# A change to a kernel

A Trainium2 kernel in raw Bass. Each change is traced through the code before it is run; then its result is given, and at the end why.

## The inputs

From the reference program:

~~~python
kernel_name = 'mk_lm_tower_d1_tok_ids1024_r4_3bb9a3'
~~~

The reference program's inputs, by name, type and shape:

~~~text
x: int32 [8, 256]
L0_tok_emb: float32 [7500, 256]
L0_tok_attn_w: float32 [4, 4, 256, 256]
L0_tok_attn_b: float32 [4, 4, 256]
L0_tok_ln_a: float32 [4, 2, 256]
L0_tok_ln_b: float32 [4, 2, 256]
L0_tok_w1: float32 [4, 256, 1024]
L0_tok_b1: float32 [4, 1024]
L0_tok_w2: float32 [4, 1024, 256]
L0_tok_b2: float32 [4, 256]
L0_tok_norm_a: float32 [256]
L0_tok_norm_b: float32 [256]
L0_attn_gamma: float32 [256]
L0_attn_w_qkv: float32 [256, 3072]
L0_attn_w_out: float32 [1024, 256]
L0_attn_pm_k: float32 [16, 16, 64]
L0_attn_pm_v: float32 [16, 16, 64]
L0_ffn_gate_w: float32 [256, 16]
L0_ffn_gate_b: float32 [16]
L0_ffn_ew1: float32 [16, 256, 512]
L0_ffn_ew3: float32 [16, 256, 512]
L0_ffn_ew2: float32 [16, 512, 256]
L0_ffn_sw1: float32 [2, 256, 512]
L0_ffn_sw3: float32 [2, 256, 512]
L0_ffn_sw2: float32 [2, 512, 256]
~~~

## The kernel

This version passes the check below. Parts that the changes do not touch are left out, as marked.

~~~python
import concourse.bass as bass
from concourse import mybir
from contextlib import ExitStack
import numpy as np
F32 = mybir.dt.float32
I32 = mybir.dt.int32
U32 = mybir.dt.uint32
ALU = mybir.AluOpType
ACT = mybir.ActivationFunctionType
AX = mybir.AxisListType
P = 128
B, S, D = 8, 256, 256
NT = S // P
KD = D // P
PAIRS = B // 2
L, H, DK, F, V = 4, 16, 16, 1024, 7500
# ... lines 17 to 31 left out
R_BV, R_BO, R_B2 = 0, 1, 2
class Tally:
# ... lines 34 to 38 left out
    def up(self, ins, by=1):
        ins.then_inc(self.sem, by)
        self.n += by
    def wait(self, eng, n=None, t=None):
        base = self.base if t is None else t * self.per
        eng.wait_ge(self.sem, base + self.credit + (self.n if n is None else n))
    def whole(self):
        assert self.n == self.per, (self.sem, self.n, self.per)
class SecondNorm:
    def __init__(self, sb, sem):
# ... lines 49 to 56 left out
        self.s_var, self.s_sd, self.s_yn = sem("w_var_ready"), sem("w_sd_ready"), sem("w_yn_ready")
    def root(self, nc, pool, expo, s, second):
        a = s % 2
        pool.wait_ge(self.s_var, 2 * s + second + 1)
        if second:
# ... lines 62 to 65 left out
    def step(self, nc, dve, chain, held, h, normab, s, n):
        a = s % 2
        def stats_into(mvs):
            chain.wait(dve)
# ... lines 70 to 73 left out
            chain.wait(dve)
# ... lines 75 to 80 left out
        if n == 1:
            dve.wait_ge(self.s_sd, 2 * s + 1)
            chain.up(nc.vector.tensor_scalar(self.den[a][:], self.sd[a][:], float((D / (D - 1)) ** 0.5), TOK_EPS, ALU.mult, ALU.add))
            chain.wait(dve)
            chain.up(nc.vector.reciprocal(self.rstd[a][:], self.den[a][:]))
            chain.wait(dve)
# ... lines 87 to 90 left out
        if n == 2:
            chain.wait(dve)
            chain.up(nc.vector.tensor_tensor(h[:, s], h[:, s], normab[:, 0:1, :].to_broadcast((P, NT, D)), ALU.mult))
            chain.wait(dve)
            chain.up(nc.vector.tensor_tensor(h[:, s], h[:, s], normab[:, 1:2, :].to_broadcast((P, NT, D)), ALU.add))
        if n == 3:
            chain.up(stats_into(self.mv2))
            chain.wait(dve)
            chain.up(nc.vector.tensor_scalar(self.den[a][:], self.mv2[a][:, :, 1], LN_EPS, RMS_EPS, ALU.add, ALU.mult))
            chain.wait(dve)
            nc.vector.tensor_tensor(self.den[a][:], self.den[a][:], self.mv2[a][:, :, 1], ALU.add).then_inc(self.s_var, 1)
        if n == 4:
# ... lines 103 to 106 left out
            last.then_inc(self.s_yn, 1)
def embed_and_encoder(nc, io, h, ident, weights, wqkv, wout, norm, normab, gamma, pmk, w_yT, w_qT0, w_kT0):
    JOBS = L * B
    GROUPS = 4
    ctx = ExitStack()
    with ctx:
        sb = lambda name, shape, dt=F32: ctx.enter_context(nc.sbuf_tensor(name, shape, dt))
        pb = lambda name, shape: ctx.enter_context(nc.psum_tensor(name, shape, F32))
        sem = lambda name: ctx.enter_context(nc.semaphore(name))
# ... lines 116 to 135 left out
        yT = [sb(f"yT{k}", [P, KD, S]) for k in (1, 2)]
# ... lines 137 to 141 left out
        rinv = sb("rinv", [P, NT * H])
        probs = [sb(f"probs{i}", [P, 2, S]) for i in range(8)]
        pts = [sb(f"pts{i}", [P, 2, NT, P]) for i in range(8)]
        rb = sb("rb", [P, NT, H, DK])
        rT = sb("rT", [P, KD, S])
        oT = sb("oT", [P, KD, S])
        aT = sb("aT", [P, FT, S])
        scratch = sb("scratch", [P, 9])
        bank = [pb(f"bank{i}", [P, 512]) for i in range(8)]
        order = []
        SECOND = {(JOBS, 0): [("w", "yT", 0), ("w", "q", 0)], (JOBS, 1): [("w", "q", 1), ("w", "q", 2)], (JOBS, 2): [("w", "q", 3)],
                  (JOBS + 1, 0): [("w", "k", 0)], (JOBS + 1, 1): [("w", "k", 1), ("w", "k", 2), ("w", "k", 3)]}
        def use(u, b):
            if 0 <= u[0] < JOBS:
                order.append((u, b))
        use((0, "yT"), 4), use((0, "q"), 7), use((0, "k"), 5)
        for j in range(JOBS + 2):
# ... lines 159 to 177 stand in the diff
        s_const = sem("s_const")
        s_w2, s_w2c = sem("s_w2"), sem("s_w2c")
        s_rest = sem("s_rest")
        s_idx = sem("s_idx")
        s_gather = [sem(f"s_gather{s}") for s in range(B)]
        s_h = sem("s_h")
        s_w = [sem(f"s_w{i}") for i in range(2)]
        s_wf = [sem(f"s_wf{i}") for i in range(2)]
        s_full = [sem(f"s_full{i}") for i in range(8)]
        s_free = [sem(f"s_free{i}") for i in range(8)]
        s_max, s_rb, s_half, s_step = sem("max_ready"), sem("rb_ready"), sem("half_ready"), sem("dve_step")
        s_yn, s_var, s_sd = ([sem(f"{n}{k}_ready") for k in (1, 2)] for n in ("yn", "var", "sd"))
        NLOAD = 3
        def acquire(pe, u):
            b, n = place[u]
            pe.wait_ge(s_free[b], n + 1)
            return bank[b]
# ... lines 195 to 205 left out
        real = lambda j: 0 <= j < JOBS
# ... lines 207 to 209 left out
        def _(sp):
# ... lines 211 to 221 left out
            for l in range(1, L):
                if l >= 2:
                    evacuated(sp, ((l - 1) * B - 1, "down", 1))
# ... lines 225 to 234 left out
        def _(pool):
# ... lines 236 to 258 left out
            for j in range(JOBS + 1):
                if real(j + 1) and j > 0:
                    root(1, j + 1)
                if j == JOBS - 4:
                    norm.root(nc, pool, expo, 0, 0)
                if j == JOBS - 2:
                    norm.root(nc, pool, expo, 1, 1)
                if real(j - 1):
                    root(2, j - 1)
                if j == JOBS - 4:
                    norm.root(nc, pool, expo, 0, 1)
                if j == JOBS - 3:
                    norm.root(nc, pool, expo, 1, 0)
        @block.tensor
        def _(pe):
# ... lines 274 to 282 left out
            def y_T(j):
                if real(j):
                    transposed((j, "yT"), yn[0], s_yn[0], j + 1)
            def y2_T(j):
                if real(j):
                    transposed((j, "y2T"), yn[1], s_yn[1], j + 1)
            def r_T(j):
                if real(j):
                    transposed((j, "rT"), rb[:].rearrange("p i n d -> p i (n d)"), s_rb, j + 1)
            def feature_major(j, name, n):
                if not real(j):
                    return
                if name == "q":
                    evacuated(pe, (j, "yT"))
                    if j % B == 0:
                        pe.wait_ge(s_w[buf(j)], 16 * NLOAD * (j // (2 * B) + 1))
                g = acquire(pe, (j, name))
                for m in range(KD):
                    for k in range(KD):
                        last = pe.matmul(g[:, m * S:(m + 1) * S], wqkvo[buf(j)][:, n, k, m * P:(m + 1) * P],
                                         yT[0][:, k, :], start=(k == 0), stop=(k == KD - 1))
                filled(last, (j, name))
# ... lines 305 to 311 left out
            def values(j):
                if j == 0:
                    pe.wait_ge(s_rest, 32)
                if real(j):
                    token_major(j, "v", yT[0], 2)
            def project_out(j):
                if real(j):
                    evacuated(pe, (j, "o"))
                    token_major(j, "wo", oT, 3)
            def scores(j, c):
                if not real(j):
# ... lines 323 to 335 left out
            def turn_probs(j, c, n):
                if not real(j):
                    return
                g = acquire(pe, (j, "pt", 4 * c + n))
                evacuated(pe, (j, "S", 4 * c + n))
                p = probs[(4 * c + n) % 8]
                for x in range(2):
                    for kb in range(NT):
                        last = pe.transpose(g[:, (NT * x + kb) * P:(NT * x + kb + 1) * P], p[:, x, kb * P:(kb + 1) * P], ident[:])
                filled(last, (j, "pt", 4 * c + n))
            def pv(j, c):
                if not real(j):
                    return
                if c == 0:
                    acquire(pe, (j, "o"))
                    evacuated(pe, (j, "v"))
                for n in (2, 3):
                    evacuated(pe, (j, "pt", 4 * c + n))
                qt, ch = c // 2, c % 2
                for x in range(2):
                    for kb in range(NT):
                        for n in range(4):
                            out = bank[6][32 * n:32 * n + 32, ch * S + qt * P:ch * S + (qt + 1) * P]
                            last = pe.matmul(out, v[j % 2][:, kb, 4 * ch + n, x, :], pts[(4 * c + n) % 8][:, x, kb, :],
                                             start=(x == 0 and kb == 0), stop=(x == 1 and kb == NT - 1))
                if c == GROUPS - 1:
                    filled(last, (j, "o"))
            def ffn_up(j, i):
                if not real(j):
                    return
                if i == 0:
                    evacuated(pe, (j, "y2T"))
                    if j % B == 0:
                        pe.wait_ge(s_wf[buf(j)], 16 * (j // (2 * B) + 1))
                g = acquire(pe, (j, "up", i))
                for m in range(2):
                    f = 2 * i + m
                    for k in range(KD):
                        last = pe.matmul(g[:, m * S:(m + 1) * S], w1[buf(j)][:, k, f * P:(f + 1) * P],
                                         yT[1][:, k, :], start=(k == 0), stop=(k == KD - 1))
                filled(last, (j, "up", i))
            def ffn_down(j, i):
                if not real(j):
                    return
                if i == 0:
                    for n in (0, 2, 3):
                        evacuated(pe, (j, "up", n))
                g = acquire(pe, (j, "down", i))
                for f in range(FT):
                    last = pe.matmul(g[:, 0:D], aT[:, f, i * P:(i + 1) * P], w2[buf(j)][:, f, :],
                                     start=(f == 0), stop=(f == FT - 1))
                filled(last, (j, "down", i))
            def second(u):
                _, n, i = u
                g = acquire(pe, u)
                if n == "yT":
                    pe.wait_ge(norm.s_yn, 1)
                    for k in range(KD):
                        for i in range(NT):
                            last = pe.transpose(g[:, k * S + i * P:k * S + i * P + P], norm.yn[:, i, k * P:(k + 1) * P], ident[:])
                    return filled(last, u)
                if n == "q" and i == 0:
                    pe.wait_ge(s_w2, 32)
                    evacuated(pe, ("w", "yT", 0))
                for x in range(2):
                    m = "qk".index(n) * CT + 2 * i + x
                    for k in range(KD):
                        last = pe.matmul(g[:, x * S:(x + 1) * S], wqkv[:, k, m * P:(m + 1) * P],
                                         w_yT[:, k, :], start=(k == 0), stop=(k == KD - 1))
                filled(last, u)
            y_T(0)
            feature_major(0, "q", 0)
            feature_major(0, "k", 1)
# ... lines 409 to 450 stand in the diff
                if not real(j):
                    return
                if name == "yT" and j % B == 0:
                    act.wait_ge(s_w[buf(j)], 16 * NLOAD * (j // (2 * B) + 1))
                g = take(act, (j, name))
                for k in range(KD):
                    last = nc.scalar.activation(yT[ln][:, k, :], g[:, k * S:(k + 1) * S], ACT.Identity,
                                                scale=cols[buf(j)][:, C_LNA + 2 * ln + k:C_LNA + 2 * ln + k + 1],
                                                bias=cols[buf(j)][:, C_LNB + 2 * ln + k:C_LNB + 2 * ln + k + 1])
                release(last, (j, name))
            def exps(j, c, n):
                if not real(j):
                    return
                u = 4 * c + n
                act.wait_ge(s_max, 16 * j + u + 1)
                g = bank[place[j, "S", u][0]]
                for x in range(2):
                    col = (c // 2) * H + 8 * (c % 2) + 2 * n + x
                    last = nc.scalar.activation(probs[u % 8][:, x, :], g[:, x * S:(x + 1) * S], ACT.Exp,
                                                bias=nmax[j % 2][:, col:col + 1], accum_out=rsum[j % 2][:, col:col + 1])
                release(last, (j, "S", u))
            def copy_pt(j, c, n):
                if not real(j):
                    return
                u = (j, "pt", 4 * c + n)
                g = take(act, u)
                release(nc.scalar.activation(pts[(4 * c + n) % 8][:], g[:].rearrange("p (x k s) -> p x k s", x=2, k=NT), ACT.Copy), u)
            def r_out(j):
                if not real(j):
                    return
                g = take(act, (j, "rT"))
                release(nc.scalar.activation(rT[:], g[:], ACT.Copy), (j, "rT"))
            def relu(j, i):
                if not real(j):
                    return
                g = take(act, (j, "up", i))
                for m in range(2):
                    f = 2 * i + m
                    last = nc.scalar.activation(aT[:, f, :], g[:, m * S:(m + 1) * S], ACT.Relu,
                                                bias=cols[buf(j)][:, C_B1 + f:C_B1 + f + 1])
                release(last, (j, "up", i))
            def k_out(j):
                if not real(j):
                    return
                g = take(act, (j, "k"))
                for m in range(KD):
                    last = nc.scalar.activation(kT[j % 2][:, m, :], g[:, m * S:(m + 1) * S], ACT.Identity,
                                                bias=cols[buf(j)][:, C_BK + m:C_BK + m + 1])
                release(last, (j, "k"))
            def second_out(u):
                _, n, i = u
                if n == "k":
                    return
                g = take(act, u)
                if n == "yT":
                    act.wait_ge(s_w2c, 48)
                    for k in range(KD):
                        last = nc.scalar.activation(w_yT[:, k, :], g[:, k * S:(k + 1) * S], ACT.Copy, scale=gamma[:, k:k + 1])
                else:
                    last = nc.scalar.activation(w_qT0[:, 2 * i:2 * i + 2, :], g[:].rearrange("p (x s) -> p x s", x=2),
                                                ACT.Copy, scale=float(DH2 ** -0.5))
                release(last, u)
            act.wait_ge(s_half, 1)
            nc.scalar.activation(warm[:], half[:, 0:1], ACT.Exp)
            y_out(0, "yT", 0)
            k_out(0)
# ... lines 517 to 544 stand in the diff
                nc.vector.memset(scratch[:, i:i + 1], 0.0).then_inc(s_free[i], 1)
            dve.wait_ge(s_idx, 16)
            step = Tally(s_step, 0)
            step.up(nc.vector.tensor_copy(idxf[:], idx[:]))
            step.wait(dve)
            step.up(nc.vector.tensor_scalar(idxn[:], idxf[:], 0.0, float(V), ALU.is_lt, ALU.mult))
            step.wait(dve)
            step.up(nc.vector.tensor_tensor(idxf[:], idxf[:], idxn[:], ALU.add))
            step.wait(dve)
            step.up(nc.vector.tensor_scalar(idxn[:], idxf[:], 0.0, float(V - 1), ALU.max, ALU.min))
            step.wait(dve)
            nc.vector.tensor_copy(idxu[:], idxn[:]).then_inc(s_idx, 1)
            for x in range(2):
                step.up(nc.vector.memset(v[x][:], 0.0))
            dve.wait_ge(s_const, 32)
            def after_held():
                step.wait(dve)
                step.up(nc.vector.memset(scratch[:, 8:], 0.0))
            def positions(s):
                dve.wait_ge(s_gather[s], 16 * NT)
                step.up(nc.vector.tensor_tensor(h[:, s], h[:, s], pe_sb[:], ALU.add))
            def stats_of(k, j):
                if not real(j):
# ... lines 568 to 573 left out
                step.up(last)
# ... lines 575 to 578 left out
            def normalise(k, j):
                if not real(j):
                    return
                dve.wait_ge(s_sd[k - 1], j + 1)
                step.up(nc.vector.tensor_scalar(den[k - 1][:], sd[k - 1][:], float((D / (D - 1)) ** 0.5), TOK_EPS, ALU.mult, ALU.add))
                step.wait(dve)
                step.up(nc.vector.reciprocal(rstd[k - 1][:], den[k - 1][:]))
                step.wait(dve)
                for i in range(NT):
                    last = nc.vector.tensor_scalar(yn[k - 1][:, i, :], h[:, j % B, i, :], mv[k - 1][:, i, 0:1],
                                                   rstd[k - 1][:, i:i + 1], ALU.subtract, ALU.mult)
                last.then_inc(s_yn[k - 1], 1)
            def q_out(j):
                if not real(j):
# ... lines 593 to 602 left out
            def v_out(j):
                if not real(j):
# ... lines 605 to 615 left out
            def row_max(j, c, n):
                if not real(j):
                    return
                g = take(dve, (j, "S", 4 * c + n))
                col = (c // 2) * H + 8 * (c % 2) + 2 * n
                nc.vector.tensor_reduce(nmax[j % 2][:, col:col + 2], g[:].rearrange("p (x s) -> p x s", x=2),
                                        AX.X, ALU.max, negate=True).then_inc(s_max, 1)
            def copy_pt(j, c, n):
                if not real(j):
                    return
                u = (j, "pt", 4 * c + n)
                g = take(dve, u)
                release(nc.vector.tensor_copy(pts[(4 * c + n) % 8][:], g[:].rearrange("p (x k s) -> p x k s", x=2, k=NT)), u)
            def recips(j):
                if not real(j):
                    return
                evacuated(dve, (j, "S", 15))
                step.up(nc.vector.reciprocal(rinv[:], rsum[j % 2][:]))
                step.wait(dve)
                nc.vector.tensor_copy(rb[:], rinv[:].rearrange("p (i n x) -> p i n x", i=NT, x=1)
                                      .to_broadcast((P, NT, H, DK))).then_inc(s_rb, 1)
            def o_norm(j):
                if not real(j):
                    return
                evacuated(dve, (j, "rT"))
                g = take(dve, (j, "o"))
                release(nc.vector.tensor_tensor(oT[:].rearrange("p k s -> p (k s)"), g[:],
                                                rT[:].rearrange("p k s -> p (k s)"), ALU.mult), (j, "o"))
            def bias(j, row):
                if not real(j):
                    return
                step.wait(dve)
                step.up(nc.vector.tensor_tensor(h[:, j % B], h[:, j % B],
                                                rows[buf(j)][:, row:row + 1, :].to_broadcast((P, NT, D)), ALU.add))
# ... lines 650 to 659 stand in the diff
                u = (j, "down", i)
                g = take(dve, u)
                release(nc.vector.tensor_tensor(h[:, j % B, i, :], h[:, j % B, i, :], g[:, 0:D], ALU.add), u)
                evacuated(dve, u)
            def relu(j, i):
                if not real(j):
                    return
                g = take(dve, (j, "up", i))
                for m in range(2):
                    f = 2 * i + m
                    last = nc.vector.tensor_scalar(aT[:, f, :], g[:, m * S:(m + 1) * S],
                                                   cols[buf(j)][:, C_B1 + f:C_B1 + f + 1], 0.0, ALU.add, ALU.max)
                release(last, (j, "up", i))
            def second_norm(s, n):
                if n == 2:
                    dve.wait_ge(s_w2c, 48)
                norm.step(nc, dve, step, scratch[:, 8:], h, normab, s, n)
            def second_k_out(i):
                u = ("w", "k", i)
                g = take(dve, u)
                release(nc.vector.tensor_copy(w_kT0[:, 2 * i:2 * i + 2, :, PM:],
                                              g[:].rearrange("p (x w s) -> p x w s", x=2, w=2)), u)
            positions(0)
            stats_of(1, 0)
            normalise(1, 0)
            positions(1)
            stats_of(1, 1)
            q_out(0)
            for j in range(JOBS + 2):
                for c in range(GROUPS):
# ... lines 690 to 702 stand in the diff
                    if c == 0:
# ... lines 704 to 710 stand in the diff
                        q_out(j + 1)
                    if c == 3:
                        relu(j - 1, 1)
# ... lines 714 to 722 stand in the diff
                    if 0 <= GROUPS * (j - JOBS + 4) + c < 5:
                        second_norm(0, GROUPS * (j - JOBS + 4) + c)
                    if 0 <= GROUPS * (j - JOBS + 3) + c - 1 < 4:
                        second_norm(1, GROUPS * (j - JOBS + 3) + c - 1)
                    if (j, c) == (JOBS - 1, 0):
                        for w in range(NT):
                            nc.vector.tensor_copy(w_kT0[:, :, w, 0:PM], pmk[:, :, 0, :])
                    if (j, c) == (JOBS + 1, 0):
                        second_k_out(0)
                    if (j, c) == (JOBS + 1, 2):
                        for i in (1, 2, 3):
                            second_k_out(i)
def attention_and_shared(nc, io, h, ident, weights, wqkv, wout, norm, normab, gamma, pmk, w_yT, w_qT0, w_kT0,
                         loads, XS, half_of):
    T16 = B * NT
    GR = 4 * B
    UP = SHARED * HT
# ... lines 740 to 748 left out
    with ctx:
        sb = lambda name, shape, dt=F32: ctx.enter_context(nc.sbuf_tensor(name, shape, dt))
        sem = lambda name: ctx.enter_context(nc.semaphore(name))
# ... lines 752 to 754 left out
        yT = w_yT
# ... lines 756 to 791 left out
        before = sb("before", [P, P])
# ... lines 793 to 821 left out
        def use(u, b):
            order.append((u, b))
        for s in range(B + 1):
            for c in range(4 if seq(s) else 2):
                G = 4 * s + c
                if G < GR:
                    for j in range(4):
                        use(("S", G, j), j)
                for x, b in (("A", 7), ("B", 0)):
                    if (s, c, x) in early:
                        use(upper(early[s, c, x]), b)
                if c == 0 and seq(s):
                    use(("v", s, 0), 7), use(("v", s, 1), 0)
                if c == 0 and seq(s - 2):
                    use(("lg", s - 2), 1)
                if c == 1 and seq(s + 1):
                    use(("q", s + 1, 0), 7), use(("q", s + 1, 1), 0)
                if c == 2 and seq(s + 1):
                    use(("k", s + 1, 1), 7), use(("q", s + 1, 2), 0)
                if c == 3:
                    if seq(s + 1):
                        use(("q", s + 1, 3), 7)
                    use(("wo", s, 0), 0)
                if 1 <= G <= GR:
                    for part in range(3):
                        use(("pt", G - 1, part), 4 + part % 2)
                    use(("o", G - 1), 6)
                for x, b in (("C", 7), ("D", 2 if c == 0 else 7)):
                    if (s, c, x) in early and x == "C":
                        use(upper(early[s, c, x]), b)
                if c == 0 and seq(s):
                    use(("v", s, 2), 7), use(("v", s, 3), 3)
                if c == 0 and (s, c, "D") in early:
                    use(upper(early[s, c, "D"]), 3)
                if c == 0 and seq(s + 1):
                    use(("yT", s + 1), 7)
                if c == 1 and seq(s - 1):
                    use(("wo", s - 1, 1), 7)
                if c == 1 and seq(s + 1):
                    use(("k", s + 1, 0), 7)
                if c == 1 and (s, c, "D") in early:
                    use(upper(early[s, c, "D"]), 7)
                if c == 2 and seq(s + 1):
                    use(("k", s + 1, 2), 7)
                if c == 3 and seq(s + 1):
                    use(("k", s + 1, 3), 7)
                if c == 3 and seq(s - 1):
                    use(("xT", s - 1), 7)
        ring = 0
        for q in range(EARLY, PAIRS * SLOTS):
            t, n = divmod(q, SLOTS)
            if n < 2 * UP:
                use(("up", t) + divmod(n, UP), ring % 7)
                ring += 1
            elif (n - 2 * UP) % 4 == 0:
                use(("down", t, (n - 2 * UP) // 4), ring % 7)
                ring += 1
            if q == LAST_X:
                use(("xT", B - 1), ring % 7)
                ring += 1
            if q == LAST_LG:
                use(("lg", B - 1), ring % 7)
                ring += 1
            if q == KEYS_AT:
                use(("search",), 7)
# ... lines 887 to 912 left out
        def _(sp):
# ... lines 914 to 927 left out
            for e in range(2):
                loads.up(sp, e)
                loads.down(sp, e)
# ... lines 931 to 959 left out
        def _(pe):
# ... lines 961 to 974 left out
            def turn_probs(G, part):
                u = ("pt", G, part)
                g = acquire(pe, u)
                p = probs[G % 2]
                if part == 0:
                    pe.wait_ge(s_probs, G + 1)
                if part < 2:
                    for n in range(4):
                        last = pe.transpose(g[:, n * P:(n + 1) * P], p[:, PM:, 4 * part + n], ident[:])
                else:
                    last = pe.transpose(g[:, 0:P], p[:, 0:PM, :].rearrange("p e n -> p (e n)"), ident[:])
                filled(last, u)
            def pv(G):
                w, half = G % 4 // 2, G % 2
                if G == 0:
                    pe.wait_ge(s_const, 32)
                if half == 0:
                    evacuated(pe, ("v", G // 4, 2 * w))
                    evacuated(pe, ("v", G // 4, 2 * w + 1))
                o = acquire(pe, ("o", G))
                for part in (1, 2):
                    evacuated(pe, ("pt", G, part))
                for hl in (0, 1), (2, 3), (4, 5), (6, 7):
                    for val, own in ((pmv, False), (v[:, w, :], True)):
                        for n in hl:
                            r, hd = slice(64 * (n % 2), 64 * (n % 2) + 64), 8 * half + n
                            last = pe.matmul(o[r, (n // 2) * P:(n // 2 + 1) * P], val[:, hd * DH2:(hd + 1) * DH2],
                                             pts[:, n if own else 8, :], start=not own, stop=own)
                filled(last, ("o", G))
            def y_T(s):
                u = ("yT", s)
                g = acquire(pe, u)
                pe.wait_ge(norm.s_yn, s + 1)
# ... lines 1008 to 1011 left out
            def project(n, s, i):
                u = (n, s, i)
                if n == "q" and i == 0:
                    evacuated(pe, ("yT", s))
                g = acquire(pe, u)
                if n in "qk":
                    for x in range(2):
                        m = "qk".index(n) * CT + 2 * i + x
                        for k in range(KD):
                            last = pe.matmul(g[:, x * S:(x + 1) * S], wqkv[:, k, m * P:(m + 1) * P],
                                             yT[:, k, :], start=(k == 0), stop=(k == KD - 1))
                else:
                    w, half = divmod(i, 2)
                    for k in range(KD):
                        last = pe.matmul(g[:], yT[:, k, w * P:(w + 1) * P],
# ... lines 1027 to 1029 left out
            def project_out(s, i):
                u = ("wo", s, i)
# ... lines 1032 to 1057 left out
            def up(u):
                _, t, a, i = u
                e, m = divmod(i, HT)
# ... lines 1061 to 1067 left out
            def down(t, a, i, part):
                u = ("down", t, a)
# ... lines 1070 to 1073 left out
                for k in range(HALF * part, HALF * (part + 1)):
                    e, m = divmod(k, HT)
# ... lines 1076 to 1084 left out
            for s in range(B + 1):
                for c in range(4 if seq(s) else 2):
# ... lines 1087 to 1096 left out
                    if 1 <= G <= GR:
                        turn_probs(G - 1, 0)
                        turn_probs(G - 1, 1)
# ... lines 1100 to 1106 left out
                    if 1 <= G <= GR:
                        turn_probs(G - 1, 2)
                    if c == 0 and seq(s - 2):
                        logits(s - 2)
                    if c == 0 and G >= 1:
                        pv(G - 1)
# ... lines 1113 to 1119 left out
                    if c > 0 and G <= GR:
                        pv(G - 1)
# ... lines 1122 to 1156 left out
            for q in range(EARLY, PAIRS * SLOTS):
                t, n = divmod(q, SLOTS)
                if n < 2 * UP:
                    up(("up", t) + divmod(n, UP))
                else:
                    a, m = divmod(n - 2 * UP, 4)
                    down(t, a, *divmod(m, 2))
# ... lines 1164 to 1169 left out
        def _(act):
            def exps(G, j):
                if G >= GR:
                    return
                act.wait_ge(s_max, 4 * G + j + 1)
                g = bank[place["S", G, j][0]]
                for x in range(2):
                    col = 4 * (j // 2) + j % 2 + 2 * x
                    last = nc.scalar.activation(probs[G % 2][:, :, col], g[:, x * KEYS2:(x + 1) * KEYS2], ACT.Exp,
                                                bias=nmax[G % 2][:, col:col + 1], accum_out=rsum[G % 2][:, col:col + 1])
                release(last, ("S", G, j))
            def copy_pt(G, part):
                if not 0 <= G < GR:
                    return
                u = ("pt", G, part)
                g = take(act, u)
                n, to = (4, 4 * part) if part < 2 else (1, 8)
                release(nc.scalar.activation(pts[:, to:to + n, :], g[:, 0:n * P].rearrange("p (n s) -> p n s", n=n), ACT.Copy), u)
# ... lines 1188 to 1200 left out
            def v_out(s, i):
                if seq(s):
                    u = ("v", s, i)
                    w, half = divmod(i, 2)
                    g = take(act, u)
                    release(nc.scalar.activation(v[:, w, half * 512:(half + 1) * 512], g[:], ACT.Copy), u)
            def y_out(s):
                if seq(s):
                    u = ("yT", s)
                    g = take(act, u)
                    for k in range(KD):
                        last = nc.scalar.activation(yT[:, k, :], g[:, k * S:(k + 1) * S], ACT.Copy, scale=gamma[:, k:k + 1])
                    release(last, u)
# ... lines 1214 to 1242 left out
            def stored(t):
                for a in range(2):
                    s = 2 * t + a
                    evacuated(act, ("down", t, a))
                    act.dma_start(io["out"].rearrange("(s i p) d -> s p i d", p=P, i=NT)[s], h[:, s]).then_inc(loads.s_base, 16)
            for s in range(B + 1):
                for c in range(4 if seq(s) else 2):
                    G = 4 * s + c
                    exps(G, 0)
                    exps(G, 1)
# ... lines 1253 to 1260 left out
                    if c != 1 or s < B:
                        copy_pt(G - 1, 0)
                    exps(G, 2)
                    exps(G, 3)
# ... lines 1265 to 1271 left out
                    copy_pt(G - 1, 2)
# ... lines 1273 to 1284 left out
                    if c == 0:
                        v_out(s, 3)
                        y_out(s + 1)
                    if c == 3:
                        x_out(s - 1)
            for q in range(EARLY, PAIRS * SLOTS):
                t, n = divmod(q, SLOTS)
                if n < 2 * UP:
                    silus(("up", t) + divmod(n, UP))
# ... lines 1294 to 1302 left out
        def _(dve):
            for i in range(8):
                nc.vector.memset(scratch[:, i:i + 1], 0.0).then_inc(s_free[i], 1)
            step = Tally(s_step, 0)
            held = scratch[:, 8:9]
            step.up(nc.vector.memset(ones[:], 1.0))
            step.up(nc.vector.memset(found[:], -1))
            for w in range(NT):
                last = nc.vector.tensor_copy(kT[1][:, :, w, 0:PM], pmk[:, :, 0, :])
            step.up(last)
            def do(ins):
                step.up(ins)
                step.wait(dve)
# ... lines 1316 to 1325 left out
            def copy_pt(G):
                if not 0 <= G < GR:
                    return
                u = ("pt", G, 1)
                g = take(dve, u)
                release(nc.vector.tensor_copy(pts[:, 4:8, :], g[:].rearrange("p (n s) -> p n s", n=4)), u)
# ... lines 1332 to 1339 left out
            def normalise(s, n):
                if seq(s):
                    norm.step(nc, dve, step, held, h, normab, s, n)
            def k_out(s, i):
                if seq(s):
                    u = ("k", s, i)
                    g = take(dve, u)
                    release(nc.vector.tensor_copy(kT[s % 2][:, 2 * i:2 * i + 2, :, PM:],
                                                  g[:].rearrange("p (x w s) -> p x w s", x=2, w=2)), u)
            def wo_out(s, i):
                if seq(s):
                    u = ("wo", s, i)
                    g = take(dve, u)
                    release(nc.vector.tensor_tensor(h[:, s, i, :], h[:, s, i, :], g[:, 0:D], ALU.add), u)
            def gate_stats(s):
                if seq(s):
                    evacuated(dve, ("wo", s, 1))
# ... lines 1357 to 1373 left out
            def choose(s, part):
# ... lines 1375 to 1381 left out
                if part == 1:
                    dve.wait_ge(s_gconst, 80)
                    if s == 0:
                        step.up(nc.vector.tensor_copy(x_all[:, :, D:D + 1], tokid[:]))
# ... lines 1386 to 1413 left out
            for s in range(B + 1):
                for c in range(4 if seq(s) else 2):
# ... lines 1416 to 1418 left out
                    if c == 2:
                        k_out(s + 1, 1)
                    copy_pt(G - 1)
                    if G >= GR:
                        ahead(s, c, "A")
                    if c == 0:
                        if s == 0:
                            normalise(1, 4)
                        normalise(s + 2, 0)
                    if c == 1:
                        normalise(s + 2, 1)
                    if c == 2:
                        gate_stats(s - 1)
                    if c == 3:
                        normalise(s + 2, 4)
# ... lines 1434 to 1439 left out
                    if c == 1:
                        wo_out(s - 1, 1)
                        normalise(s + 2, 2)
                        k_out(s + 1, 0)
                    if c == 2:
                        k_out(s + 1, 2)
                        normalise(s + 2, 3)
                        gate_norm(s - 1)
                    if c == 3:
                        wo_out(s, 0)
                        k_out(s + 1, 3)
# ... lines 1451 to 1520 left out
            def down_out(t, a):
                u = ("down", t, a)
# ... lines 1523 to 1526 left out
            for q in range(EARLY, PAIRS * SLOTS):
                t, n = divmod(q, SLOTS)
                search(q)
                rank(q)
                if n < 2 * UP:
                    up_out(("up", t) + divmod(n, UP))
# ... lines 1533 to 1539 left out
class ExpertLoads:
# ... lines 1541 to 1549 left out
    def down(self, sp, e):
# ... lines 1551 to 1557 left out
def experts(nc, io, ident, loads, half_of):
# ... lines 1559 to 1564 left out
    with ctx:
        sb = lambda name, shape, dt=F32: ctx.enter_context(nc.sbuf_tensor(name, shape, dt))
        sem = lambda name: ctx.enter_context(nc.semaphore(name))
# ... lines 1568 to 1612 left out
        def _(sp):
# ... lines 1614 to 1620 left out
            for e in range(E - 1):
                if e and e + 1 < E:
                    sp.wait_ge(s_rest, e)
                    loads.down(sp, e + 1)
# ... lines 1625 to 1648 left out
        def _(pe):
# ... lines 1650 to 1659 left out
            def up(e, i):
                a, u = e % 2, (e, "up", i)
                m, x = divmod(i, 2)
# ... lines 1663 to 1671 left out
            def down(e):
# ... lines 1673 to 1691 left out
            for e in range(E):
                for i in range(HT):
                    up(e, i)
                if e:
                    down(e - 1)
# ... lines 1697 to 1700 left out
            down(E - 1)
# ... lines 1702 to 1720 left out
        def _(dve):
            for i in range(6):
                nc.vector.memset(scratch[:, i:i + 1], 0.0).then_inc(s_free[i], 1)
            step = Tally(s_step, 0)
            step.up(nc.vector.memset(sums[:], 0.0))
            step.up(nc.vector.memset(rest[:], 0.0))
            def rows_out(e):
# ... lines 1728 to 1734 left out
                step.up(nc.vector.tensor_scalar(tokf[:, FULL:RT], rows[a][:, FULL:RT, D], 2.0, half_of[:, 0:1], ALU.mult, ALU.add))
                step.wait(dve)
# ... lines 1737 to 1763 left out
def build(nc, io):
    XS = nc.dram_tensor("expert_rows", [E * CAP, ROW], F32).ap()
    with ExitStack() as ctx:
        sb = lambda name, shape, dt=F32: ctx.enter_context(nc.sbuf_tensor(name, shape, dt))
        sem = lambda name: ctx.enter_context(nc.semaphore(name))
# ... lines 1769 to 1845 left out
~~~

## The check

Each version is built for the chip and then run in the instruction-level simulator with its race detector on. The run must end, and the outputs must be finite and agree with the reference within bounds. A version can fail by a data race, a semaphore race, a deadlock, NaN or inf, wrong values, a read of memory that it has not written, or a refusal by the build. The simulator fills memory that was never written with NaN and refuses most reads of bytes that still belong to an earlier tile.

## Change 1, to the kernel above

~~~diff
--- before.py
+++ after.py
@@ -159,19 +159,20 @@
             for c in range(GROUPS):
                 for n in range(4):
                     use((j, "S", 4 * c + n), n)
+                jp, cp = divmod(GROUPS * j + c - 1, GROUPS)
+                jq, cq = divmod(GROUPS * j + c - 2, GROUPS)
+                if cq == 0:
+                    use((jq, "o"), 6)
+                for n in range(4):
+                    use((jp, "pt", 4 * cp + n), 4 + n % 2)
                 if c == 0:
-                    use((j, "v"), 7), use((j - 1, "rT"), 0), use((j - 2, "down", 0), 7)
+                    use((j, "v"), 7), use((j - 2, "down", 0), 0), use((j - 1, "rT"), 7)
                 if c == 1:
-                    use((j - 1, "wo"), 7), use((j + 1, "yT"), 0), use((j - 2, "down", 1), 7)
+                    use((j - 2, "down", 1), 0), use((j - 1, "wo"), 1), use((j + 1, "yT"), 7)
                 if c == 2:
-                    use((j + 1, "q"), 7), use((j - 1, "y2T"), 0), use((j + 1, "k"), 1), use((j - 1, "up", 0), 7)
+                    use((j + 1, "q"), 7), use((j + 1, "k"), 1), use((j - 1, "y2T"), 0), use((j - 1, "up", 0), 7)
                 if c == 3:
                     use((j - 1, "up", 1), 7), use((j - 1, "up", 2), 0), use((j - 1, "up", 3), 7)
-                jp, cp = divmod(GROUPS * j + c - 1, GROUPS)
-                for n in range(4):
-                    use((jp, "pt", 4 * cp + n), 4 + n % 2)
-                if cp == 0:
-                    use((jp, "o"), 6)
                 for n, u in enumerate(SECOND.get((j, c), ())):
                     order.append((u, 2 + n % 2))
         place = {u: (b, sum(x == b for _, x in order[:n])) for n, (u, b) in enumerate(order)}
@@ -409,42 +410,40 @@
             for j in range(JOBS + 2):
                 for c in range(GROUPS):
                     jp, cp = divmod(GROUPS * j + c - 1, GROUPS)
+                    jq, cq = divmod(GROUPS * j + c - 2, GROUPS)
                     scores(j, c)
+                    pv(jq, cq)
+                    turn_probs(jp, cp, 0)
+                    turn_probs(jp, cp, 1)
+                    if (j, c) == (JOBS + 1, 0):
+                        for u in SECOND[j, c]:
+                            second(u)
                     if c == 0:
                         values(j)
+                        ffn_down(j - 2, 0)
                     if c == 1:
+                        ffn_down(j - 2, 1)
                         project_out(j - 1)
                     if c == 2:
                         feature_major(j + 1, "q", 0)
+                        feature_major(j + 1, "k", 1)
+                        y2_T(j - 1)
                     if c == 3:
                         ffn_up(j - 1, 1)
-                    turn_probs(jp, cp, 0)
-                    turn_probs(jp, cp, 1)
+                        ffn_up(j - 1, 2)
+                    turn_probs(jp, cp, 2)
+                    turn_probs(jp, cp, 3)
                     if c == 0:
                         r_T(j - 1)
                     if c == 1:
                         y_T(j + 1)
-                    if c == 2:
-                        y2_T(j - 1)
-                    if c == 3:
-                        ffn_up(j - 1, 2)
-                    turn_probs(jp, cp, 2)
-                    turn_probs(jp, cp, 3)
-                    if (j, c) == (JOBS + 1, 0):
-                        for u in SECOND[j, c]:
-                            second(u)
-                    if c < 2:
-                        ffn_down(j - 2, c)
-                    if c == 2:
-                        feature_major(j + 1, "k", 1)
-                    if c == 3:
-                        ffn_up(j - 1, 3)
-                    pv(jp, cp)
                     if (j, c) != (JOBS + 1, 0):
                         for u in SECOND.get((j, c), ()):
                             second(u)
                     if c == 2:
                         ffn_up(j - 1, 0)
+                    if c == 3:
+                        ffn_up(j - 1, 3)
         @block.scalar
         def _(act):
             def y_out(j, name, ln):
@@ -517,28 +516,23 @@
             for j in range(JOBS + 2):
                 for c in range(GROUPS):
                     jp, cp = divmod(GROUPS * j + c - 1, GROUPS)
-                    exps(j, c, 0)
-                    exps(j, c, 1)
+                    if c == 1:
+                        r_out(j - 1)
+                    if c == 2:
+                        y_out(j + 1, "yT", 0)
+                    if c == 3:
+                        relu(j - 1, 0)
+                    for n in range(4):
+                        exps(j, c, n)
                     copy_pt(jp, cp, 1)
-                    exps(j, c, 2)
-                    if c == 0:
-                        r_out(j - 1)
-                    if c == 1:
-                        y_out(j + 1, "yT", 0)
                     if c == 2:
                         y_out(j - 1, "y2T", 1)
-                        copy_pt(jp, cp, 3)
-                    exps(j, c, 3)
+                        k_out(j + 1)
                     if c == 3:
                         relu(j - 1, 2)
-                    if c != 2:
-                        copy_pt(jp, cp, 3)
-                    if c == 2:
-                        k_out(j + 1)
+                    copy_pt(jp, cp, 3)
                     for u in SECOND.get((j, c), ()):
                         second_out(u)
-                    if c == 2:
-                        relu(j - 1, 0)
         @block.vector
         def _(dve):
             for i in range(8):
@@ -650,10 +644,10 @@
             def attended(j):
                 if not real(j):
                     return
+                step.wait(dve)
                 g = take(dve, (j, "wo"))
                 release(nc.vector.tensor_tensor(h[:, j % B], h[:, j % B], g[:].rearrange("p (i d) -> p i d", i=NT), ALU.add), (j, "wo"))
                 evacuated(dve, (j, "wo"))
-                bias(j, R_BO)
             def fed_forward(j, i):
                 if not real(j):
                     return
@@ -690,13 +684,12 @@
                     jp, cp = divmod(GROUPS * j + c - 1, GROUPS)
                     if c == 0:
                         recips(j - 1)
+                    row_max(j, c, 0)
+                    row_max(j, c, 1)
                     if c == 1:
-                        fed_forward(j - 2, 0)
                         o_norm(j - 1)
                     if c == 2:
-                        fed_forward(j - 2, 1)
-                    row_max(j, c, 0)
-                    row_max(j, c, 1)
+                        normalise(2, j - 1)
                     row_max(j, c, 2)
                     row_max(j, c, 3)
                     copy_pt(jp, cp, 0)
@@ -704,7 +697,9 @@
                         v_out(j)
                         if j > 0:
                             stats_of(1, j + 1)
+                        fed_forward(j - 2, 0)
                     if c == 1:
+                        fed_forward(j - 2, 1)
                         attended(j - 1)
                         stats_of(2, j - 1)
                     if c == 2:
@@ -714,9 +709,10 @@
                     copy_pt(jp, cp, 2)
                     if c == 0:
                         normalise(1, j + 1)
-                    if c == 1:
-                        normalise(2, j - 1)
+                        bias(j - 1, R_BO)
                     if c == 2:
+                        if real(j - 1):
+                            dve.wait_ge(s_yn[1], j)
                         bias(j - 1, R_B2)
                     if c == 3:
                         relu(j - 1, 3)
~~~

### Trace

1. Inventory, in diff order.
   - Bank plan: "o" moves to the turn of `jq, cq` (two chunks back). The pt entries go ahead of the c-specific ones. down goes to bank 0, rT, y2T and yT to 7, 0 and 7, wo to 1, and k stays on 1.
   - PE loop: `pv` now runs for chunk G-2, directly after `scores`. `ffn_down`, `feature_major`, `y2_T` and `ffn_up` move.
   - ACT loop: `r_out`, `y_out` and `relu 0` move to the head of the following chunk, and four `exps` run in a row.
   - DVE: `attended` gains `step.wait` and loses `bias(j, R_BO)`.
   - DVE loop: `fed_forward`, `normalise(2, ...)` and the R_BO bias move. A wait on `s_yn[1]` is added before the R_B2 bias.

2. Does the plan match PE issue order on each bank?
   - Bank 7, plan: v, rT (c0), yT (c1), q, up0 (c2), up1, up3 (c3). PE: `values`, `r_T`, `y_T`, q, `ffn_up 0`, 1, 3. Equal.
   - Bank 0, plan: S, down0; S, down1; S, y2T; S, up2. PE issues the same.
   - Bank 1: S; S, wo; S, k; S. Equal.
   - Banks 4/5: pt 0,1,2,3 alternate in both.
   - Bank 6: o only. It is planned at c = 2, where `pv(j, 0)` acquires it.
   - First trips: (0,0) gives jq = -1, cq = 2; (0,1) gives (-1,3). Both are unreal. (0,2) gives (0,0), the first o.
   - Banks 2/3: seconds follow S. At (JOBS+1,0) no S, v or down uses those banks, so issuing k0 early keeps the order. k3 on bank 2 waits for k1, released by `second_k_out(1)` at (JOBS+1,2). Before that DVE needs only down 1, which PE issues before the seconds.

3. Do pts and probs hold long enough? `pts[(4 * c + n) % 8]` has two halves by chunk parity. At turn G, `pv` reads the half of G-2 while copies write the half of G-1. The half of G-2 is rewritten at turn G+1, by copies that first `take` a pt filled after `pv(G-2)` in PE order. The Trainium skill's TensorE page states that matmuls start and complete in program order. For pts n = 0 and 1 there is no explicit wait, but n = 2 and n = 3 come from the same engines afterwards, and turns 2 and 3 could only acquire banks 4/5 once copies 0 and 1 had released them. `probs`: `exps` of G+2 wait on `s_max`, hence on `scores(G+2)`, issued after turn G+1 transposed chunk G.

4. Is `o` complete? The last `pv(j-1, 3)` runs at (j,1) and calls `filled`; `o_norm(j-1)` takes it at (j,1). For the last job that is (JOBS,1), inside the loop. `v[j % 2]` is read until (j+1,1) and overwritten by `v_out(j+2)`, whose fill comes later on PE.

5. Deadlock at c = 0. DVE: `recips(j-1)` needs S15 evacuated, done by ACT at (j-1,3). Row maxima follow, then copy 0, `v_out`, `fed_forward(j-2, 0)`. PE needs bank 0 from `exps(j,0,0)`, which needs only row_max 0. Turn 2 needs copy 0, and turn 3 needs ACT copy 1 after four exps; all four maxima precede copy 0. `r_T` needs `v_out`. No cycle.

6. Deadlock at c = 1. ACT's head `r_out(j-1)` needs `r_T` from the end of c = 0. DVE `o_norm` sits before row_max 2 and needs rT evacuated (ACT head, before exps) and o filled (PE before turn_probs, needing older pts). `project_out` needs o released and bank 1 from exps 1. `attended` takes wo later. `y_T(j+1)` needs rT evacuated and `normalise(1, j+1)` from c = 0. It closes on those lines.

7. Deadlock at c = 2. ACT's head `y_out(j+1)` uses yT from c = 1. DVE runs row_max 0,1, then `normalise(2, j-1)`, waiting for Pool's `root(2, j-1)`. Could Pool be stuck ahead of it? At j = JOBS-2, `norm.root(..., 1, 1)` waits for the w variance from `second_norm(1, 3)` at (JOBS-2,0). At JOBS-4, `second_norm(0, 0)` comes at c = 0. Both are earlier on DVE. PE's q, k, y2_T need yT evacuated, exps 1 and 0, and that normalise. ACT evacuates y2T, then k; neither needs a later PE item. `ffn_up 0` needs `q_out`, which precedes DVE copy 2.

8. Deadlock at c = 3. `scores(j,3)` needs y2T, k released: done in c = 2. `relu 0` at ACT's head frees bank 7 for up1, DVE `relu 1` frees it for up3, and up2 takes bank 0 after exps 0. ACT takes up2 before copy 3, and PE issues up2 before turn 3. Fine.

9. Is `h` ordered on DVE? `bias(j-1, R_BO)` at (j,0) starts with `step.wait` and increments step. `attended` now begins with `step.wait`, so it sees that sum, then adds wo and waits with `evacuated(dve, (j, "wo"))` before `stats_of(2, j-1)`. Layer norm 1 of job j-1 already ran at (j-2,0), so it does not see the bias. The sum is unchanged but for rounding.

10. Could the R_B2 bias overwrite `h` while normalise reads it? `dve.wait_ge(s_yn[1], j)`: normalise for jobs 0..j-1 gives exactly j increments. Closed, for j = 1 (value 1) and j = JOBS (value 32).

11. Does `fed_forward` see R_B2? It has no step wait. For a middle j, `recips(j-1)` at (j,0) waits for step after its own increment, covering the bias from (j-1,2). At JOBS+1 recips is skipped. Down 0 then needs up 3 released by DVE `relu(JOBS-1, 3)`, issued after the bias on the FIFO Vector queue, and PE's fill returns to DVE. That round trip is the closing line.

12. Weights: `rows[buf]` for R_BO is read after `v_out(j-1)` of the same job used rows. The load wait inside `v_out` is left out, so it is not judged. Reload waits for down 1 of the old layer's last job, after both biases. yT[0] is rewritten at (j,2), after `values(j)`; rT and oT are rewritten only after fills that follow their readers.

13. Weighing: banks, slots, waits and sums agree at the first, middle and last trips. The riskiest new access is the delayed `pv` reading pts beside fresh copies, closed by the parity in `pts[(4 * c + n) % 8]` and the later take. The early R_BO sum is closed by `step.wait(dve)` in `attended`. The forecast is a pass, with residual doubt in the omitted bodies.

Verdict before the run: it passes the check (chance of passing: 90 in 100).

### Result

The version passed the check. It also gave the right result on a Trainium2 chip.

## Why change 1 passed

A near version failed with a data race:

~~~text
RaceCondition: Single-core race (core 0)
WRITE(h) without proper synchronization with prior op READ(h) which is DVE instruction #2101, but this WRITE is only synchronized with DVE instructions through #2100.
Prior Instruction I-16393 : DVE TensorScalarPtr wait:S[dve_step]>=449 out=[dt.float32@yn2_set:[[512, 128], [1, 256]]] in=[dt.float32@h_set+3584:[[4096, 128], [1, 256]], dt.float32@mv2_set:[[4, 128], [1, 1]], dt.float32@rstd2_set:[[2, 128], [1, 1]]] op0=AluOpType.subtract reverse0=False op1=AluOpType.mult reverse1=False apply_transpose=False is_tensor_scalar_addr=False is_scalar_tensor_tensor=False is_tensor_tensor_scan=False negate_second_output=False 
[cut]
~~~

From that version to this one:

~~~diff
--- before.py
+++ after.py
@@ -712,4 +712,6 @@
                         bias(j - 1, R_BO)
                     if c == 2:
+                        if real(j - 1):
+                            dve.wait_ge(s_yn[1], j)
                         bias(j - 1, R_B2)
                     if c == 3:
~~~

The two instructions of `normalise(2, j - 1)` that read `h` come after its last `step.up`, and only `s_yn[1]` is raised behind them, so the `step.wait(dve)` inside `bias` does not cover them. The new `dve.wait_ge(s_yn[1], j)` does: jobs 0 to j-1 give j increments, each on the last read of its job.

The near version lacks only that wait and its `real(j - 1)` guard. Its message shows the read at `h_set+3584`: 7 × 512, slot 7, i = 0, with output to `yn2_set`. The write is not printed. It is likely `bias(j - 1, R_B2)` at j = JOBS = 32, job 31. For earlier jobs in slot 7, `copy_pt(jp, cp, 2)` waits for a PE fill issued after `y2_T(j - 1)`, which waits on `s_yn[1]`. At j = 32 the row maxima, pt copies and `q_out` are unreal, so nothing intervenes.

Before the change, `fed_forward(j - 2, 1)` stood between normalise and bias. Its `evacuated(dve, u)` waited on a later Vector instruction, covering the reads through the FIFO queue (helper body left out). The change moved it ahead of normalise.

The deciding rule, that a same-engine overwrite on Vector needs a completion wait that covers the read, or an explicit drain after it, is shown by the message. The Vector page measures only read-after-write.

The trace in hindsight. Step 10 decided it: it asked about the overwrite of `h`, quoted the wait and counted its value correctly at 1 and 32. It did not say that only j = 32 lacks the pt round trip, nor that `fed_forward` had given the cover before. Step 13 ranked the `pts` reads as the riskiest access instead. One detail of step 1 is false: it lists y2T among the entries that change bank, but y2T was on bank 0 before the change too. Step 12 takes the use of `rows` from the left-out body of `v_out`; the bank and release steps lean on left-out helper bodies. The simulator pass settles those doubts for the checker, and the chip run gave the right result.

To carry over. When Vector operations are reordered in a software pipeline, check each in-place write against earlier reads that raise a different semaphore. Trace the drain trips too, where unreal jobs remove the round trips that ordered the steady state.
